# A change to a kernel

A Trainium2 kernel in Tile. Each change is traced through the code before it is run; then its result is given, and at the end why.

## The inputs

From the reference program:

~~~python
kernel_name = 'mk_gnn_resnorm_d2_gnn_r32_086d25'
~~~

The reference program's inputs, by name, type and shape:

~~~text
x: float32 [3125, 256]
src: int32 [53125]
dst: int32 [53125]
edge_attr_32: float32 [53125, 32]
edge_type_3: int32 [53125]
L0_gnn_w1q: float32 [256, 256]
L0_gnn_b1q: float32 [256]
L0_gnn_w1k: float32 [256, 256]
L0_gnn_b1k: float32 [256]
L0_gnn_w1v: float32 [256, 256]
L0_gnn_b1v: float32 [256]
L0_gnn_w1s: float32 [256, 256]
L0_gnn_b1s: float32 [256]
L0_gnn_g1: float32 [256]
L0_gnn_be1: float32 [256]
L0_gnn_w2q: float32 [256, 256]
L0_gnn_b2q: float32 [256]
L0_gnn_w2k: float32 [256, 256]
L0_gnn_b2k: float32 [256]
L0_gnn_w2v: float32 [256, 256]
L0_gnn_b2v: float32 [256]
L0_gnn_w2s: float32 [256, 256]
L0_gnn_b2s: float32 [256]
L0_gnn_g2: float32 [256]
L0_gnn_be2: float32 [256]
L1_gnn_W: float32 [3, 3, 256, 256]
L1_gnn_root: float32 [3, 256, 256]
L1_gnn_bias: float32 [3, 256]
L1_gnn_nn_w: float32 [256, 32]
L1_gnn_nn_b: float32 [256]
~~~

## The kernel

This version passes the check below. Parts that the changes do not touch are left out, as marked.

~~~python
from contextlib import ExitStack
import concourse.bass as bass
import concourse.tile as tile
from concourse import mybir
from concourse.masks import make_identity
from concourse._compat import with_exitstack
F32 = mybir.dt.float32
BF16 = mybir.dt.bfloat16
F8 = mybir.dt.float8e4
I32 = mybir.dt.int32
AF = mybir.ActivationFunctionType
OP = mybir.AluOpType
AX = mybir.AxisListType
PSUM = bass.MemoryType.PSUM
DRAM = bass.MemoryType.DRAM
P = 128
N = 3125
NT = 25
NP = NT * P
NL = N - (NT - 1) * P
D = 256
H = 4
HD = D // H
HC = HD + 1
AC = H * HC
R = 3
E = 53125
T = 416
EP = T * P
TF = E // P
TR = E - TF * P
# ... lines 32 to 34 left out
KA = 98
KB = ND * R
PADDST = KA * ND - 1
DD = 32
PW = 36
G = 8
NG = T // G
CH = 8
NCH = T // CH
ZROW = EP
BIG = 1e30
EPS = 1e-5
FP = 64
PR = T // 2
Q4 = T // 4
# ... lines 50 to 56 stand in the diff
KW = D + 1
SLACK = 2
def last_group(i, rows):
# ... lines 60 to 65 stand in the diff
        if i == len(values) or values[i] != values[first]:
            yield first, i, values[first]
            first = i
def bc(ap, axis, n):
    a = ap.unsqueeze(axis)
    shape = list(a.shape)
    shape[axis] = n
    return a.to_broadcast(shape)
def rows_of(idx):
    return bass.IndirectOffsetOnAxis(ap=idx, axis=0)
def view(t, offset, ap):
    a = t[:] if not isinstance(t, bass.AP) else t
    return bass.AP(tensor=a.tensor, offset=a.offset + offset, ap=ap)
def floor42(V, sp, v, shape, name):
    qi = sp.tile(shape, I32, name=name + "_i")
# ... lines 81 to 84 left out
    V.scalar_tensor_tensor(m, q, -float(KN), v, op0=OP.mult, op1=OP.add)
    t = sp.tile(shape, F32, name=name + "_t")
    for op, d in ((OP.is_lt, 1.0), (OP.is_ge, -1.0)):
        edge = 0.0 if op == OP.is_lt else float(KN)
        V.tensor_single_scalar(t, m, edge, op=op)
# ... lines 90 to 93 left out
def gnn_kernel(ctx: ExitStack, tc: tile.TileContext, A, out):
    nc = tc.nc
    V, S, TE, GP, SY = nc.vector, nc.scalar, nc.tensor, nc.gpsimd, nc.sync
    const = ctx.enter_context(tc.tile_pool(name="look", bufs=1))
    dram = ctx.enter_context(tc.tile_pool(name="lookd", bufs=1, space=DRAM))
    pen_d = dram.tile([FP + EP + 2 * P], F32, name="pen_rows")
    ld_d = dram.tile([EP], F32, name="ld_rows")
    kv_1 = dram.tile([NP, KV], F32, name="kv_tab1")
    ident = const.tile([P, P], F32, name="identf")
    make_identity(nc, ident)
    ones = const.tile([P, P], F32, name="oness")
    V.memset(ones, 1.0)
    src_c = const.tile([P, T], I32, name="src_c")
    nr_c = const.tile([P, T], F32, name="nr_c")
# ... lines 108 to 114 stand in the diff
    k_high = const.tile([P, Q4], F32, name="k_high")
    flag = const.tile([1, 1], I32, name="flag")
    xT = const.tile([P, 2, NP], F32, name="xT")
    nnw = const.tile([P, D], F32, name="nnwf")
    L = dict(ident=ident, nnw=nnw, ones=ones, src_c=src_c, nr_c=nr_c, kr_c=kr_c, g_off=g_off, q_row=q_row, k_off=k_off,
             g_low=g_low, g_high=g_high, k_low=k_low, k_high=k_high, pen_d=pen_d, ld_d=ld_d, kv_1=kv_1, xT=xT)
    with tc.tile_pool(name="lk", bufs=1) as sp, tc.tile_pool(name="lkw", bufs=2) as wp, \
            tc.tile_pool(name="lkps", bufs=1, space=PSUM) as ps, \
            tc.tile_pool(name="lkps2", bufs=2, space=PSUM) as ps2:
        x = sp.tile([P, NT, D], F32, name="xf")
# ... lines 125 to 128 left out
        rows = {}
        for name in ("dst", "src", "edge_type_3"):
            t = sp.tile([RB, B, P], I32, name=name + "_r")
            if name == "dst":
                GP.iota(t[:, B - 1, :].rearrange("r (a c) -> r a c", c=32), pattern=[[1, 4], [0, 32]], base=N,
# ... lines 134 to 142 left out
        w, bias = kv_weights(tc, A, 1, sp)
# ... lines 144 to 148 left out
        V.tensor_copy(d, rows["dst"])
# ... lines 150 to 155 left out
        first, last = ends[:, 0, :], ends[:, 1, :]
# ... lines 157 to 165 left out
        V.tensor_tensor(v[:, :, :P - 1], d[:, :, :P - 1], d[:, :, 1:], op=OP.subtract)
        V.tensor_reduce(worst[:RB, 0:1], v[:, :, :P - 1], AX.XY, OP.max)
        c = sp.tile([64, T], F32, name="c64")
        V.tensor_tensor(c, halves[:, 0, :], halves[:, 1, :], op=OP.subtract)
        V.tensor_reduce(worst[:64, 1:2], c, AX.X, OP.max)
        V.tensor_tensor(c[:, :T - 1], halves[:, 1, :T - 1], halves[:, 0, 1:], op=OP.subtract)
# ... lines 172 to 174 left out
        TE.transpose(wt, worst, ident)
        w1 = sp.tile([3, 1], F32, name="w1")
        V.tensor_reduce(w1, wt, AX.X, OP.max)
        wu = ps.tile([P, T], F32, name="smallps")[:1, :3]
        TE.transpose(wu, w1, ident[:3, :3])
        bad = sp.tile([1, 6], F32, name="bad")
        V.tensor_reduce(bad[:, 0:1], wu, AX.X, OP.max)
        r1 = sp.tile([1, T], F32, name="r1")
        for i, (tiles, width) in enumerate(((2, W2), (4, KN), (G, P))):
            n = T // tiles
# ... lines 185 to 191 stand in the diff
        V.tensor_tensor(ahead, first[:, G::G], ahead, op=OP.subtract)
        V.tensor_reduce(bad[:, 5:6], ahead, AX.X, OP.max)
        need = sp.tile([1, NG - 1], F32, name="need")
        least = [max([0] + [(i + 1) * m for m in (KM, P) for i in range(NT) if last_group(i, m) <= g])
                 for g in range(NG - 1)]
        for a, b, m in runs(least):
            V.memset(need[:, a:b], float(m))
        V.tensor_tensor(need, need, first[:, G::G], op=OP.subtract)
        V.tensor_reduce(bad[:, 4:5], need, AX.X, OP.max)
        lim = sp.tile([1, PR], F32, name="lim")
        for a, b, m in runs([query_blocks(g) for g in range(NG)]):
            V.memset(lim[:, 4 * a:4 * b], float(m * P - W2 if m < NT else BIG))
        V.tensor_tensor(lim, first[:, ::2], lim, op=OP.subtract)
# ... lines 205 to 227 left out
        _, dm = floor42(V, sp, d.rearrange("r b c -> r (b c)"), [RB, B * P], "d42")
# ... lines 229 to 232 left out
        V.tensor_copy(s_f, rows["src"])
        nr = sp.tile([RB, B, P], F32, name="nr")
        V.tensor_single_scalar(rows["dst"], rows["dst"], P - 1, op=OP.bitwise_and)
        V.tensor_copy(nr, rows["dst"])
        for col, u in ((src_c, s_f), (nr_c, nr), (kr_c, kr)):
# ... lines 238 to 240 left out
            V.tensor_copy(col, t)
        pid = sp.tile([P, 1], F32, name="pid")
        GP.iota(pid, pattern=[[0, 1]], base=0, channel_multiplier=1, allow_small_or_imprecise_dtypes=True)
        V.tensor_copy(q_row, first[:, ::2])
        ni = sp.tile([1, NG], I32, name="ni")
        V.tensor_single_scalar(ni, q_row[:, ::4], 7, op=OP.logical_shift_right)
        nf = sp.tile([1, NG], F32, name="nf")
        V.tensor_copy(nf, ni)
        V.tensor_scalar(g_off, nf, float(AC), None, op0=OP.mult)
# ... lines 250 to 256 stand in the diff
            t = sp.tile([P, 1], F32, name=f"pt{m}")
            for e in range(m, P, m):
                V.tensor_single_scalar(t, pid, float(e), op=OP.is_ge)
                V.scalar_tensor_tensor(pm, t, -float(m), pm, op0=OP.mult, op1=OP.add)
            b = ps.tile([P, T], F32, name="smallps")
            TE.matmul(b[:, :n], ones[:1, :], u, start=True, stop=True)
            V.tensor_scalar(low, b[:, :n], pm, None, op0=OP.is_le)
            V.tensor_scalar(high, low, -1.0, 1.0, op0=OP.mult, op1=OP.add)
        raw = sp.tile([P, 2, DD], F32, name="nnw_raw")
        SY.dma_start(raw, A["L1_gnn_nn_w"].rearrange("(k p) d -> p k d", p=P))
        t = ps2.tile([P, T], F32, name="colf")[:DD, :D]
        for k in range(2):
            TE.transpose(t[:, k * P:(k + 1) * P], raw[:, k, :], ident)
        for k in (0, 64):
            S.copy(nnw[k:k + DD, :], t)
            SY.dma_start(nnw[k + DD:k + DD + 1, :], A["L1_gnn_nn_b"].unsqueeze(0))
        for i in range(0, NT, 2):
# ... lines 274 to 281 left out
            st = wp.tile([P, 2, KV], F32, name="kvs")
            store_keys_values(tc, i, n, bias, pj, st, kv_1)
    go = nc.values_load(flag, min_val=0, max_val=1,
                        skip_runtime_bounds_check_because="the result of a comparison")
# ... lines 286 to 289 left out
def kv_weights(tc, A, n, sp):
    SY = tc.nc.sync
    w = sp.tile([P, 2, 2 * D], F32, name="wkv")
    bias = sp.tile([P, 2 * D], F32, name="bkv")
# ... lines 294 to 302 left out
def store_keys_values(tc, i, n, bias, pj, st, table):
    V, SY = tc.nc.vector, tc.nc.sync
    V.tensor_tensor(st[:, :n, :D], pj[:, :n, :D], bc(bias[:, :D], 1, n), op=OP.add)
    for u in range(n):
        v4 = st[:, u, D:].rearrange("p (h c) -> p h c", h=H)
        V.tensor_tensor(v4[:, :, :HD], pj[:, u, D:].rearrange("p (h c) -> p h c", h=H),
                        bias[:, D:].rearrange("p (h c) -> p h c", h=H), op=OP.add)
    V.memset(st[:, :n, D:].rearrange("p t (h c) -> p t h c", h=H)[:, :, :, HD:], 1.0)
    SY.dma_start(table[i * P:(i + n) * P, :].rearrange("(i p) c -> p i c", p=P), st[:, :n, :])
@with_exitstack
def sorted_edges(ctx: ExitStack, tc: tile.TileContext, A, out, L):
    nc = tc.nc
    V, S, TE, GP, SY = nc.vector, nc.scalar, nc.tensor, nc.gpsimd, nc.sync
    ident = L["ident"]
    def gather(dst, table, idx):
        return GP.indirect_dma_start(out=dst, out_offset=None, in_=table, in_offset=rows_of(idx))
    const = ctx.enter_context(tc.tile_pool(name="sc", bufs=1))
    dram = ctx.enter_context(tc.tile_pool(name="sd", bufs=1, space=DRAM))
    iota = const.tile([P, P], F32, name="iotas")
# ... lines 322 to 336 stand in the diff
    ident, iota, dram, gather, xT = L["ident"], L["iota"], L["dram"], L["gather"], L["xT"]
    scale = HD ** -0.5
    with tc.tile_pool(name="a1", bufs=1) as one, tc.tile_pool(name="kvf", bufs=6) as kp, \
            tc.tile_pool(name="a3", bufs=3) as sp, tc.tile_pool(name="a2", bufs=2) as sp2, \
            tc.tile_pool(name="qdp", bufs=2, space=PSUM) as qps, \
            tc.tile_pool(name="a1p", bufs=1, space=PSUM) as ps1, tc.manual_schedule():
        acc = one.tile([P, (NT + 1) * AC], F32, name="accf")
        al = one.tile([P, T + 2, H], F32, name="alf")
        stats = one.tile([P, 2, NT, 6], F32, name="bnst")
        neg = one.tile([G * H, G * H], F32, name="negi")
        soft = ps1.tile([P, 512], F32, name="soft")
        node = ps1.tile([P, 2, P], F32, name="nodeps")
        part = ps1.tile([P, 2, P], F32, name="partps")
        alt_p = soft[:G * H, :3 * P].rearrange("r (s e) -> r s e", s=3)
        less_p = soft[:, 3 * P:3 * P + G * H]
# ... lines 352 to 358 stand in the diff
            qw = sp.tile([P, D], F32, name="qw")
            _, at = nc.values_load_multi_w_load_instructions(
                L["q_row"][:, g * 4:g * 4 + 4], engines=[SY.engine], min_val=0, max_val=N + 3,
                skip_runtime_bounds_check_because="a pair's first dst: a node, or one of the padding's")
            for a in range(4):
                SY.dma_start(qw[a * W2:(a + 1) * W2, :], q_tab[bass.ds(at[a], W2), :])
            lds[g], qws[g] = ldb, qw
        def penalties(g):
            pn = sp.tile([G * H, 2 * P + 1], F32, name="pn")
            SY.dma_start(pn, view(L["pen_d"], g * G * P, [[P, G], [0, H], [1, 2 * P + 1]]))
            pns[g] = pn
        def rows(g, table):
            kv = kp.tile([P, G, KV], F32, name="kvg")
            for j in range(G):
                gather(kv[:, j, :], table[:, :], L["src_c"][:, g * G + j:g * G + j + 1])
            kvs[g] = kv
        def windows(g):
            oht = sp2.tile([P, 2, P], F32, name="oht")
            V.tensor_scalar(oht.rearrange("p k e -> p (k e)"), lds.pop(g), L["wid"], None, op0=OP.is_equal)
# ... lines 378 to 390 left out
        def turn(g):
            for s in range(3):
                TE.transpose(alt_p[:, s, :], al[:, g * G + s:g * G + s + G, :].rearrange("p t h -> p (t h)"), ident)
# ... lines 394 to 423 left out
        def add(g):
            if g % 4 == 0:
                tos[g // 4] = nc.values_load_multi_w_load_instructions(
                    L["g_off"][:, g:g + 4], engines=[V.engine], min_val=0, max_val=(NT - 1) * AC,
                    skip_runtime_bounds_check_because="the block of a group's first dst, at most that of the padding's")[1]
            po = pos.pop(g)
            for m, e in ((L["g_low"], 0), (L["g_high"], AC)):
                c = acc[:, bass.ds(tos[g // 4][g % 4] + e, AC)]
                V.scalar_tensor_tensor(c, po, m[:, g:g + 1], c, op0=OP.mult, op1=OP.add)
# ... lines 433 to 439 left out
        def finish(i):
            blk = slice(i * P, (i + 1) * P)
            q = {}
            def divide():
                a = acc[:, i * AC:(i + 1) * AC].rearrange("p (h c) -> p h c", h=H)
                rd = sp2.tile([P, H], F32, name="rdf")
                V.tensor_single_scalar(rd, a[:, :, HD], 1e-30, op=OP.max)
                V.reciprocal(rd, rd)
                q["a"] = sp2.tile([P, D], F32, name="naf")
                V.tensor_tensor(q["a"].rearrange("p (h c) -> p h c", h=H), a[:, :, :HD], bc(rd, 2, HD), op=OP.mult)
            def skip(p):
                for c in range(2):
                    for k in range(2):
                        TE.matmul(p[:, c, :], wqs[:, k, D + c * P:D + (c + 1) * P], xT[:, k, blk],
                                  start=(k == 0), stop=False)
                    TE.matmul(p[:, c, :], q["a"][:, c * P:(c + 1) * P], ident, start=False, stop=True)
            def keep(p):
                for c in range(2):
                    S.activation(xT[:, c, blk], p[:, c, :], AF.Identity, bias=cols[:, 0, c:c + 1])
            def stat():
                e = P if i < NT - 1 else NL
# ... lines 461 to 484 stand in the diff
                V.bn_aggr(mv[:, c, :], stats[:, c].rearrange("p i s -> p (i s)"))
            sc = one.tile([P, 2, 2], F32, name=f"sc{n}")
            S.activation(sc[:, 0, :], mv[:, :, 1], AF.Sqrt, bias=L["eps"])
            V.reciprocal(sc[:, 0, :], sc[:, 0, :])
            V.tensor_mul(sc[:, 0, :], sc[:, 0, :], cols[:, 1, :])
            V.tensor_mul(sc[:, 1, :], mv[:, :, 0], sc[:, 0, :])
            V.tensor_sub(sc[:, 1, :], cols[:, 2, :], sc[:, 1, :])
            return sc
        def normalise(sc, a, b):
            for c in range(2):
                y = xT[:, c, a:b]
                S.activation(y, y, AF.Identity, scale=sc[:, 0, c:c + 1], bias=sc[:, 1, c:c + 1])
                V.scalar_tensor_tensor(y, y, 0.1, y, op0=OP.mult, op1=OP.max)
        GP.iota(iota, pattern=[[1, P]], base=0, channel_multiplier=0, allow_small_or_imprecise_dtypes=True)
        for k in range(P // W2):
            GP.iota(L["wid"][k * W2:(k + 1) * W2, :], pattern=[[0, 1]], base=0, channel_multiplier=1,
# ... lines 501 to 503 left out
        for n in (1, 2):
# ... lines 505 to 515 left out
            else:
                w2, bias2 = kv_next
                kv_tab = dram.tile([NP, KV], F32, name="kv_tab2")
                normalise(sc, 0, 2 * P)
                for i in range(0, NT, 2):
                    m = min(2, NT - i)
                    pj = qps.tile([P, 2, 2, D], F32, name="qdf").rearrange("p a k c -> p a (k c)")
                    keys_values(tc, xT, i, m, w2, pj)
                    if i + 2 < NT:
                        normalise(sc, (i + 2) * P, min(i + 4, NT) * P)
                    if i % 8 == 0:
                        st = kp.tile([P, G, KV], F32, name="kvg")
                    store_keys_values(tc, i, m, bias2, pj, st[:, i % 8:i % 8 + m], kv_tab)
                    V.memset(acc[:, i * AC:(i + 2) * AC], 0.0)
            for g in range(2):
                rows(g, kv_tab)
            for i in range(QB):
                project_queries(i)
            for g in range(3):
                loads(n, g)
# ... lines 536 to 544 stand in the diff
                    loads(n, it + 3)
# ... lines 546 to 553 stand in the diff
                if it < NG:
                    queries(it, 1)
                    logits(it, 0)
                if 0 <= it - 4 < NG:
                    sums(it - 4)
                if 0 <= it - 2 < NG:
                    maxima(it - 2)
                if 0 <= it - 1 < NG:
                    turn(it - 1)
                if it < NG:
                    logits(it, 1)
                if 0 <= it - 2 < NG:
                    weigh(it - 2, G if it < NG else 4)
                if 0 <= it - 3 < NG:
                    nodes_of(it - 3)
                if 0 <= it - 4 < NG:
                    add(it - 4)
# ... lines 571 to 579 stand in the diff
                    keeps.append(lambda keep=keep: keep(part))
                    stat.append(f)
                elif i < NT:
                    project_queries(i)
                    i += 1
                while done < NT and it - 4 == last_group(done, P):
                    ready.append(finish(done))
                    ready[-1][0]()
                    done += 1
                if it + 1 < NG:
                    queries(it + 1, 0)
                if it + 2 < NG:
                    rows(it + 2, kv_tab)
                elif n == 2 and len(xrs) < 2:
# ... lines 594 to 614 left out
        mv = one.tile([KM, NT, 2], F32, name="mvl")
        rs = one.tile([KM, 2, NT], F32, name="rsl")
# ... lines 617 to 625 left out
        steps = [(i, min(4, NT - i)) for i in range(0, NT, 4)]
        normalise(sc, 0, 4 * KM)
        t = back(*steps[0])
        for s, (i, m) in enumerate(steps):
            if s + 1 < len(steps):
                j, k = steps[s + 1]
                normalise(sc, j * KM, (j + k) * KM)
                after = back(j, k)
            for u in range(m):
                st = sp.tile([KM, 6], F32, name="lnst")
                V.bn_stats(st, t[:KM, u, :])
                V.bn_aggr(mv[:, i + u, :], st)
            e = slice(i, i + m)
            S.activation(rs[:, 0, e], mv[:, e, 1], AF.Sqrt, bias=L["eps"][:KM])
            V.reciprocal(rs[:, 0, e], rs[:, 0, e])
            V.scalar_tensor_tensor(rs[:, 1, e], mv[:, e, 0], -1.0, rs[:, 0, e], op0=OP.mult, op1=OP.mult)
            y = xrs[i // 16][:, i % 16:i % 16 + m, :]
            for u in range(m):
                S.activation(y[:, u, :], t[:KM, u, :], AF.Identity, scale=rs[:, 0, i + u:i + u + 1],
# ... lines 645 to 820 stand in the diff
    V, S, TE, GP, SY = nc.vector, nc.scalar, nc.tensor, nc.gpsimd, nc.sync
    const = ctx.enter_context(tc.tile_pool(name="const", bufs=1))
    dram = ctx.enter_context(tc.tile_pool(name="dram", bufs=1, space=DRAM))
    def gather(dst, table, idx):
        return GP.indirect_dma_start(out=dst, out_offset=None, in_=table, in_offset=rows_of(idx))
    def scatter(table, idx, src):
        return GP.indirect_dma_start(out=table, out_offset=rows_of(idx), in_=src, in_offset=None)
    ident = const.tile([P, P], F32, name="ident")
    make_identity(nc, ident)
    iota = const.tile([P, T], F32, name="iota")
    GP.iota(iota, pattern=[[1, T]], base=0, channel_multiplier=0, allow_small_or_imprecise_dtypes=True)
    pidx = const.tile([P, 1], F32, name="pidx")
    GP.iota(pidx, pattern=[[0, 1]], base=0, channel_multiplier=1, allow_small_or_imprecise_dtypes=True)
    tcol = const.tile([RB, B], F32, name="tcol")
    GP.iota(tcol, pattern=[[RB, B]], base=0, channel_multiplier=1, allow_small_or_imprecise_dtypes=True)
    ones = const.tile([P, P], F32, name="ones")
    V.memset(ones, 1.0)
    eps = const.tile([P, 1], F32, name="eps")
    V.memset(eps, EPS)
    before = const.tile([P, P], F32, name="before")
    V.tensor_scalar(before, iota[:, :P], pidx, None, op0=OP.is_lt)
    after = const.tile([P, P], F32, name="after")
# ... lines 843 to 862 left out
    L = dict(ident=ident, iota=iota, pidx=pidx, tcol=tcol, ones=ones, eps=eps, before=before, after=after,
             src_i=src_i, dst_i=dst_i, first_k=first_k, first_d=first_d, pen_d=pen_d, last_k=last_k,
             last_d=last_d, con_k=con_k, con_d=con_d, row_k=row_k, row_d=row_d, rcnt=rcnt,
             attr_t=attr_t, part_a=part_a, part_k=part_k, h=h, dram=dram, gather=gather, scatter=scatter)
    sort_edges(tc, A, L)
    with tc.tile_pool(name="aw", bufs=1) as aw:
# ... lines 869 to 888 left out
    with tc.tile_pool(name="rw", bufs=1) as rw:
        nnw = rw.tile([DD + 1, D], F32, name="nnw")
        SY.dma_start(nnw[DD:DD + 1, :], A["L1_gnn_nn_b"].unsqueeze(0))
        with tc.tile_pool(name="nps", bufs=1, space=PSUM) as ps:
# ... lines 893 to 913 left out
def sort_edges(tc, A, L):
    nc = tc.nc
    V, S, TE, GP, SY = nc.vector, nc.scalar, nc.tensor, nc.gpsimd, nc.sync
    ident, iota, pidx, tcol, ones = (L[k] for k in ("ident", "iota", "pidx", "tcol", "ones"))
    before, after, dram = L["before"], L["after"], L["dram"]
# ... lines 919 to 922 left out
    with ExitStack() as ctx:
        sp = ctx.enter_context(tc.tile_pool(name="sort", bufs=1))
        keys = ("src", "dst", "key", "a", "b")
        col = {k: sp.tile([P, T], F32, name=k + "_col") for k in keys}
        rctx = ctx.enter_context(ExitStack())
        rp = rctx.enter_context(tc.tile_pool(name="rows", bufs=1))
        def rows(name, pad):
            t = rp.tile([RB, B, P], I32, name=name + "_rows")
            a = A[name]
            V.memset(t[:, B - 1, :], pad)
            n = (B - 1) * RB * P
            SY.dma_start(t[:, :B - 1, :], a[:n].rearrange("(b r c) -> r b c", b=B - 1, c=P))
            SY.dma_start(t[:TF - (B - 1) * RB, B - 1, :], a[n:TF * P].rearrange("(r c) -> r c", c=P))
            SY.dma_start(t[TF - (B - 1) * RB:, B - 1, :TR], a[TF * P:].unsqueeze(0))
            return t
# ... lines 938 to 940 left out
        V.tensor_copy(f["dst"], dst_r)
        V.scalar_tensor_tensor(f["key"], f["dst"], float(R), typ_r, op0=OP.mult, op1=OP.add)
        V.tensor_single_scalar(dst_r, dst_r, 5, op=OP.logical_shift_right)
# ... lines 944 to 949 left out
        with tc.tile_pool(name="sps0", bufs=2, space=PSUM) as ps:
# ... lines 951 to 956 left out
        wp = ctx.enter_context(tc.tile_pool(name="sortw", bufs=2))
        tp = ctx.enter_context(tc.tile_pool(name="sortt", bufs=2))
# ... lines 959 to 962 left out
        with tc.tile_pool(name="sps1", bufs=1, space=PSUM) as ps:
# ... lines 964 to 981 left out
        V.tensor_single_scalar(has, hist, 0.0, op=OP.is_gt)
        V.scalar_tensor_tensor(tab_s[:, 0, :], base, -float(ZROW), has, op0=OP.add, op1=OP.mult)
        V.tensor_reduce(cnt_d, hist.rearrange("p (n r) -> p n r", r=R), AX.X, OP.add)
        V.tensor_single_scalar(cnt_d, cnt_d, 0.0, op=OP.is_gt)
# ... lines 986 to 1003 left out
        with tc.tile_pool(name="sps2", bufs=2, space=PSUM) as ps:
            run = base
            for c in range(NCH):
# ... lines 1007 to 1010 left out
                ab = wp.tile([KA, CH * P], BF16, name="ab")
# ... lines 1012 to 1015 left out
                lo, hi = c * CH, min((c + 1) * CH, TF)
# ... lines 1017 to 1026 left out
                for j in range(CH):
# ... lines 1028 to 1032 left out
                    nxt = tp.tile([KA, KB], F32, name="run")
# ... lines 1034 to 1036 left out
                    V.scalar_tensor_tensor(junk, kb[:, j, :], col["key"][:, t:t + 1], before,
                                           op0=OP.is_equal, op1=OP.mult, accum_out=near[:, j:j + 1])
# ... lines 1039 to 1041 left out
                pos = wp.tile([P, CH], I32, name="pos")
                V.tensor_add(pos, near, far)
                for j in range(CH):
                    st = L["scatter"](rec[:, :], pos[:, j:j + 1], cb[:, j, :])
                    tc.declare_no_dep(st.ins, group="places", reason="a permutation's rows are distinct")
                    tc.add_to_no_dep_group("places", st.ins)
    with ExitStack() as ctx:
        sp = ctx.enter_context(tc.tile_pool(name="sorted", bufs=1))
        wp = ctx.enter_context(tc.tile_pool(name="sortedw", bufs=3))
        ps = ctx.enter_context(tc.tile_pool(name="sps3", bufs=2, space=PSUM))
        key_c = sp.tile([P, T], F32, name="key_c")
        dst_c = sp.tile([P, T], F32, name="dst_c")
        for c in range(NCH):
# ... lines 1055 to 1060 left out
            at = wp.tile([DD + 1, CH, P], F32, name="at")
# ... lines 1062 to 1070 left out
        for k, v, first, last, con in (("k", key_c, L["first_k"], L["last_k"], L["con_k"]),
                                       ("d", dst_c, L["first_d"], L["last_d"], L["con_d"])):
# ... lines 1073 to 1105 left out
def con_t(tc, L):
    nc = tc.nc
    with tc.tile_pool(name="ctps", bufs=2, space=PSUM) as ps:
# ... lines 1109 to 1114 left out
def attention(tc, n, inp, w, bias, gb, L):
    nc = tc.nc
    V, S, TE, GP, SY = nc.vector, nc.scalar, nc.tensor, nc.gpsimd, nc.sync
    ident, iota, ones, dram, h = L["ident"], L["iota"], L["ones"], L["dram"], L["h"]
    gather, scatter, part = L["gather"], L["scatter"], L["part_a"]
# ... lines 1120 to 1123 left out
    with tc.tile_pool(name="pj", bufs=3) as sp, tc.tile_pool(name="pjps", bufs=2, space=PSUM) as ps:
# ... lines 1125 to 1141 left out
    with ExitStack() as ctx:
        one = ctx.enter_context(tc.tile_pool(name="at1", bufs=1))
        end = one.tile([G * H, NG, 2], F32, name="end")
        with tc.tile_pool(name="at", bufs=2) as sp, tc.tile_pool(name="atone", bufs=1) as sp1, \
                tc.tile_pool(name="atps1", bufs=1, space=PSUM) as ps1, \
                tc.tile_pool(name="atps2", bufs=2, space=PSUM) as ps2:
            for g in range(NG):
# ... lines 1149 to 1179 left out
                for j in range(0, G, 2):
                    pp = ps2.tile([P, 2, 512], F32, name="pp")
# ... lines 1182 to 1187 left out
        with tc.tile_pool(name="fx", bufs=1) as sp, tc.tile_pool(name="fxw", bufs=2) as wp:
# ... lines 1189 to 1198 left out
            with tc.tile_pool(name="fxps", bufs=1, space=PSUM) as ps:
# ... lines 1200 to 1223 left out
            with tc.tile_pool(name="fxps2", bufs=2, space=PSUM) as ps:
                for b in range(B):
# ... lines 1226 to 1233 left out
                    st = scatter(part[:, :], L["last_d"][:, b:b + 1], la[:, b, :])
                    tc.declare_no_dep(st.ins, group=f"la{n}", reason="rows of different tiles")
                    tc.add_to_no_dep_group(f"la{n}", st.ins)
    with tc.tile_pool(name="nd", bufs=4) as sp:
# ... lines 1238 to 1246 left out
    with tc.tile_pool(name="bn", bufs=1) as sp, tc.tile_pool(name="bnw", bufs=3) as wp, \
            tc.tile_pool(name="bnps", bufs=1, space=PSUM) as ps:
# ... lines 1249 to 1271 left out
def layer_norm(tc, x, L, p=P):
    nc = tc.nc
    V, S = nc.vector, nc.scalar
    with tc.tile_pool(name="ln", bufs=1) as sp, tc.tile_pool(name="lnw", bufs=3) as wp:
        mv = sp.tile([p, NT, 2], F32, name="mv")
        for i in range(NT):
            st = wp.tile([p, 6], F32, name="st")
            V.bn_stats(st, x[:, i, :])
            V.bn_aggr(mv[:, i, :], st)
        rs = sp.tile([p, NT], F32, name="rs")
# ... lines 1282 to 1286 left out
def relational(tc, n, w, bias, nnw, L):
    nc = tc.nc
    V, S, TE, GP, SY = nc.vector, nc.scalar, nc.tensor, nc.gpsimd, nc.sync
    ident, iota, dram, h = L["ident"], L["iota"], L["dram"], L["h"]
    gather, scatter, part, attr_t = L["gather"], L["scatter"], L["part_k"], L["attr_t"]
    h_tab = dram.tile([NP, D], F32, name=f"h_tab{n}")
    for i in range(0, NT, 5):
        SY.dma_start(h_tab[i * P:(i + 5) * P, :].rearrange("(i p) c -> p i c", p=P), h[:, i:i + 5, :])
    with tc.tile_pool(name="ed", bufs=3) as sp, tc.tile_pool(name="edps", bufs=3, space=PSUM) as ps:
        for g in range(NG):
            s = slice(g * G, (g + 1) * G)
            at = sp.tile([DD + 1, G * P], F32, name="atl")
            SY.dma_start(at, attr_t[:, g * G * P:(g + 1) * G * P])
            xs = sp.tile([P, G, D], F32, name="xs")
# ... lines 1301 to 1304 left out
            for j in range(0, G, 2):
                ew = ps.tile([P, 2, D], F32, name="ew")
# ... lines 1307 to 1311 left out
            for j in range(0, G, 2):
                pp = ps.tile([P, 2, D], F32, name="ppk")
# ... lines 1314 to 1317 left out
    with tc.tile_pool(name="rf", bufs=1) as sp, tc.tile_pool(name="rfps", bufs=2, space=PSUM) as ps:
# ... lines 1319 to 1332 left out
    with tc.tile_pool(name="rn", bufs=3) as sp, tc.tile_pool(name="rnps", bufs=2, space=PSUM) as ps:
# ... lines 1334 to 1358 left out
def kernel(**inputs):
# ... lines 1360 to 1371 left out
    for i, (shape, dtype) in enumerate(_OUTS):
        dt = _mybir.dt.from_np(_np.dtype(dtype))
        outs.append(nc.dram_tensor(f"out_{i}_dram", shape, dt, kind="ExternalOutput").ap())
# ... lines 1375 to 1379 left out
~~~

## The check

Each version is built for the chip and then run in the instruction-level simulator with its race detector on. The run must end, and the outputs must be finite and agree with the reference within bounds. A version can fail by a data race, a semaphore race, a deadlock, NaN or inf, wrong values, a read of memory that it has not written, or a refusal by the build. The simulator fills memory that was never written with NaN and refuses most reads of bytes that still belong to an earlier tile. Tile gives a tile its slot at its first write; tiles of one tag take their slots in the order in which the code first writes them, while other ready work may be reordered; a deadlock over slots is found when the kernel is built. The race detector takes semaphore waits and drains, with what follows from them, as order. Queue order serves between TensorE's matmuls and transposes, except in the row-tile case below; on another engine it does not order a compute instruction's write after an earlier compute instruction's read, whatever the distance. It also counts as data races, when nothing orders them, two engines on one PSUM bank and 32-partition quadrant, reads included; two matmuls from different row tiles of one tiling mode into one bank and quadrant; and two Pool instructions in which different Q7 cores both read or both write the same 16 partitions, the cores being counted from each operand's start partition. A wait on an engine's compute instruction covers its earlier compute instructions. Most reads of SBUF or PSUM bytes last written under another tensor's name are refused, padding included.

## Change 1, to the kernel above

~~~diff
--- before.py
+++ after.py
@@ -50,7 +50,9 @@
 W2 = 32
 KV = D + AC
 QB = 4
-CLEAR = 5
+RT = 12
+KR = 3 * RT
+LAG = 3
 KN = 42
 KM = R * KN
 KT = NT * 3
@@ -60,6 +62,15 @@
     return min(NG - 1, int((E / N * rows * (i + 1) / P + SLACK) // G))
 def query_blocks(g):
     return min(NT, QB + max(0, g - 2) // 2)
+def node_steps():
+    at = []
+    for i in range(NT):
+        at.append(min(2 * last_group(i, KM) + 1 + LAG, 2 * NG))
+        if i and at[i] < 2 * NG:
+            at[i] = max(at[i], at[i - 1] + 4)
+    return at
+def ring_tiles(g):
+    return RT + sum(s < min(2 * g + LAG, 2 * NG) for s in node_steps())
 def runs(values):
     first = 0
     for i in range(1, len(values) + 1):
@@ -108,7 +119,7 @@
     kr_c = const.tile([P, T], F32, name="kr_c")
     g_off = const.tile([1, NG], I32, name="g_off")
     q_row = const.tile([1, PR], I32, name="q_row")
-    k_off = const.tile([1, Q4], I32, name="k_off")
+    k_off = const.tile([1, 2 * Q4], I32, name="k_off")
     g_low = const.tile([P, NG], F32, name="g_low")
     g_high = const.tile([P, NG], F32, name="g_high")
     k_low = const.tile([P, Q4], F32, name="k_low")
@@ -185,7 +196,7 @@
             V.tensor_tensor(r1[:, :n], last[:, tiles - 1::tiles], first[:, ::tiles], op=OP.subtract)
             V.tensor_scalar(r1[:, :n], r1[:, :n], -float(width - 1), None, op0=OP.add)
             V.tensor_reduce(bad[:, 1 + i:2 + i], r1[:, :n], AX.X, OP.max)
-        cleared = [(CLEAR + 1 + 2 * g) * KM for g in range(NG - 1)]
+        cleared = [ring_tiles(g) * KM for g in range(NG - 1)]
         ahead = sp.tile([1, NG - 1], F32, name="ahead")
         for a, b, m in runs([float(c - 2 * KN) if c < NT * KM else BIG for c in cleared]):
             V.memset(ahead[:, a:b], m)
@@ -250,7 +261,16 @@
         lo = sp.tile([1, NG], F32, name="lo")
         V.scalar_tensor_tensor(lo, nf, -float(P), first[:, ::G], op0=OP.mult, op1=OP.add)
         kq, km = floor42(V, sp, first[:, ::4], [1, Q4], "n42")
-        V.tensor_scalar(k_off, kq, float(KW), None, op0=OP.mult)
+        kn = sp.tile([1, 2, Q4], F32, name="kn")
+        ks = sp.tile([1, 2, Q4], F32, name="ks")
+        kt = sp.tile([1, 2, Q4], F32, name="kt")
+        for e in range(2):
+            V.tensor_scalar(kn[:, e, :], kq, float(e), None, op0=OP.add)
+        V.tensor_copy(ks, kn)
+        for e in range(KR, KT + 1, KR):
+            V.tensor_single_scalar(kt, kn, float(e), op=OP.is_ge)
+            V.scalar_tensor_tensor(ks, kt, -float(KR), ks, op0=OP.mult, op1=OP.add)
+        V.tensor_scalar(k_off.rearrange("o (a e) -> o e a", e=2), ks, float(KW), None, op0=OP.mult)
         for low, high, u, n, m in ((g_low, g_high, lo, NG, P), (k_low, k_high, km, Q4, KN)):
             pm = sp.tile([P, 1], F32, name=f"pm{m}")
             V.tensor_copy(pm, pid)
@@ -322,15 +342,11 @@
     wid = const.tile([P, 1], F32, name="wid")
     eps = const.tile([P, 1], F32, name="epss")
     V.memset(eps, EPS)
-    at_d = dram.tile([DD + 1, EP], F32, name="at_d")
-    L = dict(L, gather=gather, iota=iota, wid=wid, eps=eps, at_d=at_d, dram=dram)
+    ew_d = dram.tile([2 * NG, P, 4 * D], F32, name="ew_d")
+    L = dict(L, gather=gather, iota=iota, wid=wid, eps=eps, ew_d=ew_d, dram=dram)
     h_tab = dram.tile([NT * KM, D], F32, name="h_tab0")
     window_attention(tc, A, h_tab, L)
-    with tc.tile_pool(name="rx", bufs=1) as rx, tc.tile_pool(name="rwf", bufs=2) as wp:
-        h = L["xT"].rearrange("p k n -> p (k n)")[:KM].rearrange("p (i c) -> p i c", c=D)
-        acc = rx.tile([KM, KT + 2, KW], F32, name="kacc")
-        rc = rx.tile([KM, KT], F32, name="rck")
-        window_relational(tc, A, h_tab, out, h, acc, rc, L["nnw"], wp, L)
+    window_relational(tc, A, h_tab, out, L)
 def window_attention(tc, A, h_tab, L):
     nc = tc.nc
     V, S, TE, GP, SY = nc.vector, nc.scalar, nc.tensor, nc.gpsimd, nc.sync
@@ -352,7 +368,7 @@
         S.activation(neg, ident[:G * H, :G * H], AF.Copy, scale=-1.0)
         V.memset(al[:, 0, :], 0.0)
         V.memset(al[:, T + 1, :], 0.0)
-        kvs, qws, lds, pns, ohts, qds, fs, ohs, pos, tos, abs_ = ({} for _ in range(11))
+        kvs, qws, lds, pns, ohts, qds, fs, ohs, pos, tos = ({} for _ in range(10))
         def loads(n, g):
             ldb = sp.tile([P, 2 * P], F32, name="ldb")
             SY.dma_start(ldb, view(L["ld_d"], g * G * P, [[2 * P, 4], [0, W2], [1, 2 * P]]))
@@ -461,24 +477,6 @@
                 for c in range(2):
                     V.bn_stats(stats[:, c, i, :], xT[:, c, i * P:i * P + e])
             return divide, skip, keep, stat
-        def attribute_rows(g):
-            ab = sp2.tile([P, G, DD], F32, name="ab")
-            lo, m = g * G * P, min(G, TF - g * G)
-            if m < G:
-                V.memset(ab, 0.0)
-                SY.dma_start(ab[:TR, m, :], A["edge_attr_32"][TF * P:, :])
-            SY.dma_start(ab[:, :m, :], A["edge_attr_32"][lo:lo + m * P, :].rearrange("(t e) d -> e t d", e=P))
-            abs_[g] = ab
-        def turn_attributes(g):
-            ab = abs_.pop(g)
-            for k in range(2):
-                TE.transpose(node[:, k, :], ab[:, 4 * k:4 * k + 4, :].rearrange("e t d -> e (t d)"), ident)
-        def store_attributes(g):
-            at = sp2.tile([P, 2, P], F32, name="atr")
-            S.copy(at, node)
-            for t in range(4):
-                SY.dma_start(view(L["at_d"], (g * G + t) * P, [[EP, DD], [4 * P, 2], [1, P]]),
-                             at[t * DD:(t + 1) * DD])
         def norm(n):
             mv = one.tile([P, 2, 2], F32, name=f"mv{n}")
             for c in range(2):
@@ -536,9 +534,6 @@
             penalties(0)
             windows(0)
             queries(0, 0)
-            if n == 1:
-                SY.dma_start(L["at_d"][DD, :].rearrange("(p c) -> p c", p=P), bc(L["ones"][:, :T // 4], 1, 4))
-                attribute_rows(0)
             ready, keeps, stat, done, i = [], [], [], 0, QB
             for it in range(NG + 4):
                 if it + 3 < NG:
@@ -546,8 +541,6 @@
                 if it + 1 < NG:
                     penalties(it + 1)
                     windows(it + 1)
-                if n == 1 and it + 1 < NG:
-                    attribute_rows(it + 1)
                 for f in keeps:
                     f()
                 keeps = []
@@ -571,9 +564,6 @@
                 for f in stat:
                     f()
                 stat = []
-                if n == 1 and it < NG:
-                    turn_attributes(it)
-                    keeps.append(lambda g=it: store_attributes(g))
                 if ready:
                     _, skip, keep, f = ready.pop(0)
                     skip(part)
@@ -645,176 +635,216 @@
                              bias=rs[:, 1, i + u:i + u + 1])
             SY.dma_start(h_tab[i * KM:(i + m) * KM, :].rearrange("(i p) c -> p i c", p=KM), y)
             t = after
-def window_relational(tc, A, first, out, h, acc, rc, nnw, wp, L):
+def window_relational(tc, A, first, out, L):
     nc = tc.nc
     V, S, TE, GP, SY = nc.vector, nc.scalar, nc.tensor, nc.gpsimd, nc.sync
-    ident, iota, gather = L["ident"], L["iota"], L["gather"]
-    af = acc.rearrange("p k c -> p (k c)")
-    with tc.tile_pool(name="edf", bufs=3) as sp, tc.tile_pool(name="xsf", bufs=4) as xp, \
-            tc.tile_pool(name="rnf", bufs=2) as np_, \
-            tc.tile_pool(name="edpf", bufs=2, space=PSUM) as ps, \
+    ident, iota, gather, nnw, ew_d = (L[k] for k in ("ident", "iota", "gather", "nnw", "ew_d"))
+    h = L["xT"].rearrange("p k n -> p (k n)")[:KM].rearrange("p (i c) -> p i c", c=D)
+    NQ, XB, AB = 2 * NG, 6, 3
+    with tc.tile_pool(name="rx", bufs=1) as one, tc.tile_pool(name="edf", bufs=3) as sp, \
+            tc.tile_pool(name="ewf", bufs=6) as wp, tc.tile_pool(name="rnf", bufs=2) as np_, \
+            tc.tile_pool(name="edpf", bufs=3, space=PSUM) as ps, \
             tc.tile_pool(name="rnpf", bufs=1, space=PSUM) as ps1, tc.manual_schedule():
+        acc = one.tile([KM, KR, KW], F32, name="kacc")
+        af = acc.rearrange("p k c -> p (k c)")
+        rc = one.tile([KM, KT], F32, name="rck")
+        xs = one.tile([P, XB, G, KW], F32, name="xsf")
+        ab = one.tile([P, AB, G, 64], F32, name="abf")
+        ewp = ps1.tile([P, 2, 2, D], F32, name="ewp")
+        V.memset(ab, 0.0)
+        V.memset(ab[:, :, :, DD], 1.0)
+        V.memset(xs[:, :, :, D], 1.0)
+        ats, ohs, ews, pps, tos = {}, {}, {}, {}, {}
         def weights(n):
-            w = wp.tile([P, R + 1, 2, D], F32, name="rwt")
+            w = one.tile([P, R + 1, 2, D], F32, name="rwt")
             for r in range(R):
                 SY.dma_start(w[:, r], A["L1_gnn_W"][n, r].rearrange("(k p) c -> p k c", p=P))
             SY.dma_start(w[:, R], A["L1_gnn_root"][n].rearrange("(k p) c -> p k c", p=P))
-            b = wp.tile([KM, D], F32, name="rbt")
+            b = one.tile([KM, D], F32, name="rbt")
             SY.dma_start(b, A["L1_gnn_bias"][n].partition_broadcast(KM))
             return w, b
         def attributes(g):
-            at = sp.tile([P, 4, P], F32, name="atw")
-            av = L["at_d"][:, g * G * P:(g + 1) * G * P].rearrange("d (t k e) -> d k t e", k=2, e=P)
+            a, lo, m = ab[:, g % AB], g * G * P, min(G, TF - g * G)
+            if m < G:
+                SY.dma_start(a[:TR, m, :DD], A["edge_attr_32"][TF * P:, :])
+            SY.dma_start(a[:, :m, :DD], A["edge_attr_32"][lo:lo + m * P, :].rearrange("(t e) d -> e t d", e=P))
+        def turn_attributes(g):
+            t = ps1.tile([P, 4, P], F32, name="atp")
+            for a in range(4):
+                TE.transpose(t[:, a, :], ab[:, g % AB, 2 * a:2 * a + 2, :].rearrange("e k d -> e (k d)"), ident)
+            ats[g] = t
+        def keep_attributes(g):
+            at = np_.tile([P, 4, P], F32, name="atw")
+            S.copy(at, ats[g])
+            ats[g] = at
+        def edge_weights(q):
+            g, u = divmod(q, 2)
+            for a in range(2):
+                for k in range(2):
+                    r = slice(64 * k, 64 * k + DD + 1)
+                    TE.matmul(ewp[:, k, a, :], ats[g][r, 2 * u + a, :], nnw[r, :], start=True, stop=True)
+        def keep_weights(q):
+            ew = wp.tile([P, 4, D], F32, name="ewf")
             for k in range(2):
-                SY.dma_start(at[64 * k:64 * k + DD + 1], av[:, k])
-            ats[g] = at
-        def rows(n, g, table):
-            xs = xp.tile([P, G, KW], F32, name="xsf")
-            if n == 0:
-                GP.memset(xs[:, :, D:], 1.0)
+                S.copy(ew[:, k::2, :], ewp[:, k])
+            SY.dma_start(ew_d[q], ew.rearrange("p t c -> p (t c)"))
+            ews[q] = ew
+        def load_weights(q):
+            ew = wp.tile([P, 4, D], F32, name="ewf")
+            SY.dma_start(ew.rearrange("p t c -> p (t c)"), ew_d[q])
+            ews[q] = ew
+        def rows(g, table):
             for j in range(G):
-                gather(xs[:, j, :D], table[:, :], L["src_c"][:, g * G + j:g * G + j + 1])
-            xss[g] = xs
+                gather(xs[:, g % XB, j, :D], table[:, :], L["src_c"][:, g * G + j:g * G + j + 1])
         def keys(g):
             oh = sp.tile([P, G, KM], F32, name="ohkf")
             V.tensor_tensor(oh, bc(iota[:, :KM], 1, G), bc(L["kr_c"][:, g * G:(g + 1) * G], 2, KM), op=OP.is_equal)
             ohs[g] = oh
-        def edge_weights(q):
-            g, u = divmod(q, 2)
-            ew = ps.tile([P, 2, 2, D], F32, name="ewf")
-            for a in range(2):
-                for k in range(2):
-                    r = slice(64 * k, 64 * k + DD + 1)
-                    TE.matmul(ew[:, k, a, :], ats[g][r, 2 * u + a, :], nnw[r, :], start=True, stop=True)
-            ews[q] = ew
         def messages(q):
             g, u = divmod(q, 2)
-            x4 = xss[g][:, 4 * u:4 * u + 4, :D]
-            xk = x4.rearrange("p (a k) c -> p k a c", k=2)
-            V.tensor_tensor(xk, xk, ews.pop(q), op=OP.mult)
+            x4 = xs[:, g % XB, 4 * u:4 * u + 4, :D]
+            V.tensor_tensor(x4, x4, ews.pop(q), op=OP.mult)
             S.activation(x4, x4, AF.Relu)
         def products(n, q):
             g, u = divmod(q, 2)
             wide = D + (n == 0)
-            pp = ps.tile([KM, KW], F32, name="ppf")
-            for k in range(4):
-                j = 4 * u + k
-                TE.matmul(pp[:, :wide], ohs[g][:, j, :], xss[g][:, j, :wide], start=(k == 0), stop=(k == 3))
+            pp = ps.tile([P, 2 * D], F32, name="ppf")[:KM, :KW]
+            for j in range(4 * u, 4 * u + 4):
+                TE.matmul(pp[:, :wide], ohs[g][:, j, :], xs[:, g % XB, j, :wide],
+                          start=(j == 4 * u), stop=(j == 4 * u + 3))
             pps[q] = pp
         def add(n, q):
             g, u = divmod(q, 2)
             wide = D + (n == 0)
             if u == 0:
                 tos[g] = nc.values_load_multi_w_load_instructions(
-                    L["k_off"][:, g * 2:g * 2 + 2], engines=[V.engine], min_val=0, max_val=(KT - 1) * KW,
-                    skip_runtime_bounds_check_because="the block of a four's first dst, at most that of the padding's")[1]
+                    L["k_off"][:, g * 4:g * 4 + 4], engines=[V.engine], min_val=0, max_val=(KR - 1) * KW,
+                    skip_runtime_bounds_check_because="the places in the ring of a four's first block and of the next")[1]
             pp = pps.pop(q)
-            for m, e in ((L["k_low"], 0), (L["k_high"], KW)):
-                c = af[:, bass.ds(tos[g][u] + e, wide)]
+            for m, e in ((L["k_low"], 0), (L["k_high"], 1)):
+                c = af[:, bass.ds(tos[g][2 * u + e], wide)]
                 V.scalar_tensor_tensor(c, pp[:, :wide], m[:KM, q:q + 1], c, op0=OP.mult, op1=OP.add)
         def node(n, i, nxt, w, bias):
             k3 = slice(3 * i, 3 * i + 3)
+            a3 = acc[:, 3 * (i % RT):3 * (i % RT) + 3]
             q = {}
             def means():
                 if n == 0:
-                    V.tensor_single_scalar(rc[:, k3], acc[:, k3, D], 1.0, op=OP.max)
+                    V.tensor_single_scalar(rc[:, k3], a3[:, :, D], 1.0, op=OP.max)
                     V.reciprocal(rc[:, k3], rc[:, k3])
                 q["k"] = np_.tile([KM, 3, D], F32, name="mk")
-                V.tensor_tensor(q["k"], acc[:, k3, :D], bc(rc[:, k3], 2, D), op=OP.mult)
-                if n < 2:
-                    V.memset(acc[:, k3, :], 0.0)
+                V.tensor_tensor(q["k"], a3[:, :, :D], bc(rc[:, k3], 2, D), op=OP.mult)
+                V.memset(a3, 0.0)
                 q["m"] = np_.tile([P, 2, R + 1, KM], F32, name="mts")
                 if n == 2:
                     q["x"] = np_.tile([KM, D], F32, name="xres")
                     SY.dma_start(q["x"], first[i * KM:(i + 1) * KM, :])
             def turn(c):
-                t = ps1.tile([P, 4 * KM], F32, name="mtf")
+                if c and q["end"]:
+                    t = ps.tile([P, 2 * D], F32, name="ppf")
+                else:
+                    t = ps1.tile([P, 2 * D], F32, name="mtf")
                 for b in range(3):
                     TE.transpose(t[:, b * KM:(b + 1) * KM], q["k"][:, b, c * P:(c + 1) * P], ident[:KM, :KM])
-                TE.transpose(t[:, 3 * KM:], h[:, i, c * P:(c + 1) * P], ident[:KM, :KM])
+                TE.transpose(t[:, 3 * KM:4 * KM], h[:, i, c * P:(c + 1) * P], ident[:KM, :KM])
                 S.copy(q["m"][:, c, :R].rearrange("p r (b k) -> p b r k", b=3),
                        t[:, :3 * KM].rearrange("p (b r k) -> p b r k", b=3, r=R))
-                S.copy(q["m"][:, c, R], t[:, 3 * KM:])
+                S.copy(q["m"][:, c, R], t[:, 3 * KM:4 * KM])
             def product(c):
                 if c == 0:
-                    q["o"] = ps1.tile([KM, D], F32, name="opf")
-                o = q["o"]
+                    pool, name = (ps, "ppf") if i == NT - 1 else (ps1, "opf")
+                    q["o"] = pool.tile([P, 2 * D], F32, name=name)[:KM, :D]
                 for r in range(R + 1):
-                    TE.matmul(o, q["m"][:, c, r, :], w[:, r, c, :], start=(r + c == 0), stop=(r == R and c == 1))
-                if c == 0:
+                    TE.matmul(q["o"], q["m"][:, c, r, :], w[:, r, c, :], start=(r + c == 0), stop=(r == R and c == 1))
+            def total():
+                y = h[:, i, :]
+                V.tensor_add(y, q["o"], bias)
+                if n < 2:
+                    SY.dma_start(nxt[i * KM:(i + 1) * KM, :], y)
                     return
-                V.tensor_add(h[:, i, :], o, bias)
-                if n < 2:
-                    SY.dma_start(nxt[i * KM:(i + 1) * KM, :], h[:, i, :])
-                    return
-                y = h[:, i, :]
                 V.tensor_add(y, y, q["x"])
                 st = np_.tile([KM, 6], F32, name="st")
                 V.bn_stats(st, y)
-                mv = np_.tile([KM, 2], F32, name="mvr")
-                V.bn_aggr(mv, st)
-                rs = np_.tile([KM, 1], F32, name="rsr")
-                S.activation(rs, mv[:, 1:2], AF.Sqrt, bias=L["eps"][:KM])
-                V.reciprocal(rs, rs)
-                V.tensor_scalar(y, y, mv[:, 0:1], rs, op0=OP.subtract, op1=OP.mult)
+                q["v"] = np_.tile([KM, 2], F32, name="mvr")
+                V.bn_aggr(q["v"], st)
+                q["r"] = np_.tile([KM, 1], F32, name="rsr")
+                S.activation(q["r"], q["v"][:, 1:2], AF.Sqrt, bias=L["eps"][:KM])
+            def norm():
+                y = h[:, i, :]
+                V.reciprocal(q["r"], q["r"])
+                V.tensor_scalar(y, y, q["v"][:, 0:1], q["r"], op0=OP.subtract, op1=OP.mult)
                 e = min((i + 1) * KM, N)
                 SY.dma_start(out[i * KM:e, :], y[:e - i * KM])
-            return [means, lambda: turn(0), lambda: turn(1), lambda: product(0), lambda: product(1)]
-        def start(n):
-            attributes(0)
-            attributes(1)
-            keys(0)
-            edge_weights(0)
-            edge_weights(1)
-        ats, xss, ohs, ews, pps, tos = {}, {}, {}, {}, {}, {}
-        S.memzero(acc[:, :3 * CLEAR, :])
-        start(0)
-        wb, table = weights(0), first
+            q["end"] = node_steps()[i] >= NQ - 2
+            return [means, lambda: turn(0), lambda: turn(1), lambda: product(0), lambda: product(1), total] + \
+                ([norm] if n == 2 else [])
+        for g in range(AB):
+            attributes(g)
+        for g in range(2):
+            turn_attributes(g)
+            keep_attributes(g)
+        attributes(AB)
+        turn_attributes(2)
+        keys(0)
+        for q in range(3):
+            edge_weights(q)
+            if q < 2:
+                keep_weights(q)
+        S.memzero(acc)
+        table, begin = first, node_steps()
         SY.dma_start(h, first.rearrange("(i p) c -> p i c", p=KM))
+        w, b = weights(0)
         for n in range(3):
-            w, b = wb
-            if n < 2:
-                wb = weights(n + 1)
             nxt = L["dram"].tile([NT * KM, D], F32, name=f"h_tab{n + 1}") if n < 2 else None
-            steps, i = [], 0
-            rows(n, 0, table)
-            messages(0)
-            for q in range(2 * NG):
-                g, u = divmod(q, 2)
-                if n == 0 and CLEAR + q < NT:
-                    i0 = 3 * (CLEAR + q)
-                    S.memzero(acc[:, i0:i0 + 3 if CLEAR + q < NT - 1 else KT + 2, :])
-                if u == 0:
-                    if g + 2 < NG:
-                        attributes(g + 2)
-                    if g + 1 < NG:
-                        rows(n, g + 1, table)
-                if q + 1 < 2 * NG:
-                    messages(q + 1)
-                if q:
-                    add(n, q - 1)
-                products(n, q)
+            parts = {}
+            for g in range(4):
+                rows(g, table)
+            for s in range(NQ + 1):
+                g, u = divmod(s, 2)
+                if u == 0 and g + 4 < NG:
+                    rows(g + 4, table)
+                if n == 0 and s < NQ:
+                    if u == 0 and g + 2 < NG:
+                        keep_attributes(g + 2)
+                    if s + 2 < NQ:
+                        keep_weights(s + 2)
+                elif n:
+                    if s + 4 < NQ:
+                        load_weights(s + 4)
+                if s < NQ:
+                    messages(s)
+                if s:
+                    products(n, s - 1)
+                for q in range(s - LAG, s - LAG + 1 if s < NQ else NQ):
+                    if q >= 0:
+                        add(n, q)
                 if u and g + 1 < NG:
                     keys(g + 1)
-                if q + 2 < 2 * NG:
-                    edge_weights(q + 2)
-                while i < NT and u == 0 and last_group(i, KM) < g:
-                    steps += node(n, i, nxt, w, b)
-                    i += 1
-                if steps:
-                    s = steps.pop(0)
-                    s()
-                    if s.__name__ == "means" and steps:
-                        steps.pop(0)()
-            add(n, 2 * NG - 1)
+                for f, _, _ in parts.pop(s, []):
+                    f()
+                for i in range(NT):
+                    if begin[i] == s:
+                        for k, f in enumerate(node(n, i, nxt, w, b)):
+                            if k == 0:
+                                f()
+                            else:
+                                parts.setdefault(s + k, []).append((f, i, k))
+                if n == 0:
+                    if s + 3 < NQ:
+                        edge_weights(s + 3)
+                    if u and g + 3 < NG:
+                        turn_attributes(g + 3)
+                    if u and g + 4 < NG:
+                        attributes(g + 4)
+                if n < 2 and s + 4 >= NQ and s < NQ:
+                    load_weights(s + 4 - NQ)
             if n < 2:
-                start(n + 1)
-            while i < NT:
-                steps += node(n, i, nxt, w, b)
-                i += 1
-            for s in steps:
-                s()
+                keys(0)
+            for f, _, _ in sorted(sum(parts.values(), []), key=lambda x: ((x[2] > 2) + (x[2] > 5), x[1], x[2])):
+                f()
             table = nxt
+            if n < 2:
+                w, b = weights(n + 1)
 @with_exitstack
 def general(ctx: ExitStack, tc: tile.TileContext, A, out, x):
     nc = tc.nc
~~~

### Trace

1. Hunks in order.
   - Constants: RT=12, KR=36 and LAG=3 replace CLEAR. `node_steps` and `ring_tiles` are new.
   - `k_off` doubles to [1, 208].
   - `cleared` uses `ring_tiles`.
   - kn, ks and kt reduce block numbers modulo 36.
   - DRAM `ew_d` replaces `at_d`.
   - The attribute helpers leave the attention phase.
   - `window_relational` is rewritten. It has a 36-block ring `acc`, `xs` with 6 places, `ab` with 3 places, `ewp` in PSUM, tags ewf (6), ohkf (3), atw/mk/mts/xres/st/mvr/rsr (2 each, pool "rnf"), ppf (3), and atp/mtf/opf (1 each). The node parts are spread over steps.

2. PSUM. ppf is [P,512] fp32, one bank times 3. ewp is 4 KiB, two banks. atp, mtf and opf take one each. The total is 3+2+1+1+1 = 8 banks, which just fits.
   `ewp[:, k, a, :]` puts row tile 0 (k=0) in one bank and row tile 64 (k=1) in the other, so different row tiles never share a bank. The Trainium skill's PSUM page allows that arrangement.

3. SBUF.
   - rx: kacc 37008, xsf 49344, abf 6144, rwt 8192, rbt 1024, rck 300, about 102 KB.
   - Pools: ohkf 12096, ewf 24576, rnf about 20.6 KB.
   - Outer constants: xT 25600 plus about 11 KB.
   - near 196 KB

4. Does the ring index agree with its reader? kq reaches 3128//42 = 74, so kn reaches 75. `range(36, 76, 36)` gives 36 and 72, so 75 becomes 3 and 72 becomes 0. `k_off` is written at 2a+e, and `add` reads `tos[g][2 * u + e]` from `g * 4`, which is 2q+e. These agree. The largest offset is 35*257 plus 257 wide, inside 36*257. Block 75 lands in place 3, but rows above the wrap are zero for the padding's dst (17..20 modulo 42), so only zeros are added.

5. Is a ring place cleared before reuse? `ring_tiles(g)` counts nodes begun strictly before step 2g+3, the step that adds q=2g. Nodes begin after the adds of their step, which matches the strict comparison. `S.memzero(acc)` covers the first use, and `V.memset(a3, 0.0)` in every pass leaves all 12 places zero for the next pass.

6. Attributes. In the prologue groups 0..2 are loaded, 0 and 1 turned and kept, 3 loaded into place 0 after turn 0, and 2 turned. Step 0: keep(2), whose atw slot belonged to group 0, last used by `edge_weights(1)`. Step 1: turn(3), attributes(4) into place 1. Step 97: turn(51); step 98: keep(51); step 100: edge_weights(103). Group 51 has 7 full tiles and 5 rows. The other rows of tile 7 hold finite data of group 48 and belong to padding edges, whose dst is 3125 or more and not output. Column 32 is one. Nothing unwritten is read.

7. Edge weights. `ew[:, k::2, :]` takes t=2a+k, matching `4u+2a+k` in the turned tiles. Live ewf tiles in pass 1 are s..s+4, five of six. At the turn of a pass, steps 100..103 load 0..3 while messages pop 100..103, which stays under six.

8. `xs`: rows(g+4) at step 2g writes the place of group g-2, whose last product ran at step 2g-2. Column 256 is set once and no later line writes it. ppf: at step s, products(s-1) needs the slot of s-4, which was added at step s-1. Three slots suffice. At step 104 the adds 101, 102 and 103 empty them.

9. Node steps by number: 17*126/128 = 16.734. i=0 gives 18.7//8=2, step 8. i=1 gives 4, step 12. i=21 gives 370.1//8=46, step 96. i=22 gives 386.9//8=48, step 100. i=23 gives 403.6//8=50, step 104. i=24 is capped at 51, 106 cut to 104. So nodes 23 and 24 both begin at step 104 = NQ.

10. What remains after the step loop? Node 22 has parts at 101..105, and in pass 2 also 106 (`norm`). Step 104 pops k=4. Left over are k=5 (`total`) and k=6 (`norm`) of node 22, plus all of 1..6 for 23 and 24.

11. Order of the tail: the key `((x[2] > 2) + (x[2] > 5), x[1], x[2])` puts k=1,2 first, then k=3..5 by node, then k=6. In pass 2 this runs turns of 23 and 24, total(22), products and total of 23, products and total of 24, then norm(22), norm(23), norm(24).

12. Do two buffers of rnf cover this? mts: 22's last read is product(1) at step 104, popped before, so 23 and 24 fit. opf: total(22) precedes product(0) of 23, and 24 uses ppf, so that fits too.
    For mvr: `q["v"] = np_.tile([KM, 2], F32, name="mvr")` is first written by `V.bn_aggr(q["v"], st)` in `total`, and last read by `V.tensor_scalar(y, y, q["v"][:, 0:1], q["r"], ...)` in `norm`. Totals 22, 23 and 24 all come before norm(22). Three tiles are live on two slots.

13. The third `bn_aggr`, in total(24), needs the slot of node 22's mvr. That is released only by the `tensor_scalar` of norm(22), which stands later on the same VectorE stream. rsr has the same shape: the Sqrt of total(24) writes a third tile before norm(22) reads the first. The pool is under `tc.manual_schedule()`, which by its name keeps the written order; then `bn_aggr` waits for an instruction behind it on its own engine. Only a scheduler free to lift norm(22) ahead would escape.

14. Could earlier steps trip it already? Mid-run in pass 2, node i has total at b+5 and norm at b+6, while node i+1 has its total at b+9 or later. One or two tiles are live, so the trouble is only in the final tail. Passes 0 and 1 have no `norm` and no mvr.

15. xres has a related excess. x(22) is read in total(22) in the tail, but means(23) and means(24) at step 104 already ask for two more. The SyncE queue would wait there for VectorE's total(22), which needs nothing behind that DMA. It resolves with per-engine order, but not with one global order.

16. Weighing: indices, ring, banks and rotation of the main loop hold. The tail of pass 2 asks for a third mvr and rsr tile before the first is released, on every input, since the steps are constants. Under kept program order the build should find a slot cycle. The doubt is how strictly the manual schedule holds order. Forecast: deadlock.

Verdict before the run: it deadlocks (chance of passing: 14 in 100).

### Result

The version deadlocked.

~~~text
DeadlockException: Deadlock detected!
Tile mvr_26725 (needed by I-26726, InstBNStatsAggregate from kernel.py::769) is waiting for a slot of tag 'mvr' (without tag= or offset=, a tile's tag is its name) of pool 'rnf' (bufs=2); all of that tag's slots are held by mvr_26691, mvr_26708.
If the tiles on a line above must be live at the same time, raise bufs= for their tag or give some of them another tag.
  line 1405, in kernel: with _tile.TileContext(nc) as tc:
~~~

## Trying a fix

Steps 12 and 13 found this fault. `mvr_26691` and `mvr_26708` are the tiles of nodes 22 and 23, `mvr_26725` is node 24's, and I-26726 is the `bn_aggr` in its `total`. The sort term `(x[2] > 5)` holds every `norm` back; rsr shares it.

~~~diff
--- before.py
+++ after.py
@@ -841,5 +841,5 @@
             if n < 2:
                 keys(0)
-            for f, _, _ in sorted(sum(parts.values(), []), key=lambda x: ((x[2] > 2) + (x[2] > 5), x[1], x[2])):
+            for f, _, _ in sorted(sum(parts.values(), []), key=lambda x: (x[2] > 2, x[1], x[2])):
                 f()
             table = nxt
~~~

Each tail `norm` now directly follows its own `total`, so at most one mvr and one rsr stay live there. Turns still come first, and total(22) still frees opf and the third xres slot, whose wait the message did not list. Passes 0 and 1 have no part 6 and keep their order. No space is added. The remaining risk is a race or a wrong value that the build failure hid. Chance of passing: 83 in 100.

The patched version passed the check.

The run confirms that putting each tail `norm` right behind its `total` removes the slot deadlock; the patched version was not run on a chip. It cures the fault and adds no buffer. It gives up, in the tail, the distance between a node's `total` and its `norm`. The "third xres slot" of the try is the slot that the third `xres` tile waits for: the tag has two slots. "rsr shares it" holds for three live tiles, not for a cycle: its third first write is on ScalarE, and norm(22) does not wait for that Sqrt.

## Why change 1 failed

A tag has `bufs` slots, as the message shows, and under `tc.manual_schedule()` a first write that needs one more cannot wait for a reader that stands behind it on its own engine. Before the change `product(1)` ran `bn_stats`, `bn_aggr`, the Sqrt and the `V.tensor_scalar` that reads `mvr` last in one part. No other node's `bn_aggr` could come between, so two slots were enough however the leftover parts were drained.

On a chip. The build stops while the instructions are being ordered, so no program exists and nothing reaches a chip.

The trace in hindsight. Steps 9 to 13 decided it: the starts 100, 104, 104, the sort key, and three `mvr` tiles on two slots. One remark is false: step 13 says that `rsr` has the same shape, yet its waiting write is on ScalarE and its releasing reader on VectorE, so no engine waits for an instruction behind it on its own stream. Step 13 also rested on a guess, that `tc.manual_schedule()` "by its name keeps the written order"; the result fits it, since norm(22) was not lifted ahead of the third `bn_aggr`. Step 15's doubt about `xres` is settled for the check: the patched version keeps `xres` on two slots and leaves both the `means` at step 104 and total(22) behind them, and it builds. The patch shortens the life of `rsr` together with that of `mvr`, so no run shows whether `rsr` alone would have resolved.

To carry over. When a software pipeline's leftover parts are drained in a sorted order, take each tile of a pool tag that is live in that drain, count the tiles first written from it on, itself included, before its last reader, and compare with `bufs`. Where the count is larger and all of the tag's slots are still held at a first write, see whether, under `tc.manual_schedule()`, that waiting write stands ahead of the last readers of all the holders on the same engine, a deadlock as for `mvr`, or on another engine than the last reader of one of them while that reader waits, directly or through others, neither for that write nor for anything behind it there, where the wait can resolve, as for `xres`. The steady-state spacing of the main loop does not bound the tail.
